# A change to a kernel

A Trainium2 kernel in Tile for eight cores. Each change is traced through the code before it is run; then its result is given, and at the end why.

## The inputs

From the reference program:

~~~python
kernel_name = 'mk_macaron_d1_jaxref_r4_8cde1e'
~~~

The reference program's inputs, by name, type and shape, before any split over the cores:

~~~text
L0_attn_x: bfloat16 [2, 2048, 256]
L0_attn_in_proj_w: bfloat16 [1024, 256]
L0_attn_conv_w: bfloat16 [512, 4]
L0_attn_conv_b: bfloat16 [512]
L0_attn_x_proj_w: bfloat16 [96, 512]
L0_attn_dt_proj_w: bfloat16 [512, 64]
L0_attn_dt_proj_b: bfloat16 [512]
L0_attn_A_log: bfloat16 [512, 16]
L0_attn_D: bfloat16 [512]
L0_attn_out_proj_w: bfloat16 [256, 512]
L0_attn_c_fc_w: bfloat16 [512, 256]
L0_attn_c_proj_w: bfloat16 [256, 512]
L0_ffn_gate_w: bfloat16 [8, 256]
L0_ffn_gate_b: bfloat16 [8]
L0_ffn_W1: bfloat16 [8, 256, 1024]
L0_ffn_b1: bfloat16 [8, 1024]
L0_ffn_W2: bfloat16 [8, 1024, 256]
L0_ffn_b2: bfloat16 [8, 256]
~~~

## The kernel

This version passes the check below. Parts that the changes do not touch are left out, as marked.

~~~python
from contextlib import ExitStack, contextmanager
import concourse.bass as bass
import concourse.tile as tile
from concourse import mybir
from concourse.kernels.custom_comms.mesh import (
    tile_mesh_allgather_device,
    tile_mesh_alltoall_device,
    tile_mesh_reducescatter_device,
)
BF = mybir.dt.bfloat16
F32 = mybir.dt.float32
U32 = mybir.dt.uint32
I32 = mybir.dt.int32
I16 = mybir.dt.int16
ALU = mybir.AluOpType
# ... lines 16 to 21 stand in the diff
RMS_EPS = 1.1920928955078125e-07
def input_shard_spec():
    q = ("core_b", "hbm")
    a = ("core_a", "core_b", "hbm")
# ... lines 26 to 36 left out
class K:
    def __init__(self, tc, ins, outs, es):
        self.tc, self.nc, self.ins, self.out = tc, tc.nc, ins, outs[0]
        self.cst = es.enter_context(tc.sbuf_pool(name="cst", bufs=1))
        self.keep = es.enter_context(tc.sbuf_pool(name="keep", bufs=1))
        self.st = es.enter_context(tc.sbuf_pool(name="st", bufs=3))
        self.dr = es.enter_context(tc.tile_pool(name="dr", bufs=1, space=bass.MemoryType.DRAM))
        self.pa = es.enter_context(tc.psum_pool(name="pa", bufs=4))
        self.pb = es.enter_context(tc.psum_pool(name="pb", bufs=4))
# ... lines 46 to 48 left out
    def ps(self, shape, dt=F32, pool=None):
        self.nt += 1
        if pool is None:
            return self.pa.tile(shape, dt, name=f"psa{self.nt}", tag="a")
        return pool.tile(shape, dt, name=f"psb{self.nt}", tag="b")
    def setup(self):
        nc, ins, c = self.nc, self.ins, self.cst
# ... lines 56 to 58 left out
        self.xin = c.tile([128, 4, 256], BF, name="xin")
        first = []
        for h in range(2):
            first.append(nc.sync.dma_start(out=self.xin[:, 2 * h:2 * h + 2, :],
# ... lines 63 to 67 left out
        nc.scalar.dma_start(out=self.gb[:], in_=ins["L0_ffn_gate_b"][:].unsqueeze(0).to_broadcast([128, 8]))
# ... lines 69 to 91 left out
        self.h128 = c.tile([128, NH], I16, name="h128")
# ... lines 93 to 96 left out
        self.idb = c.tile([128, 128], BF, name="idb")
# ... lines 98 to 124 left out
        self.part = [self.dr.tile([4096, 256], BF, name=f"part{i}") for i in range(2)]
# ... lines 126 to 140 left out
    def warm(self, n):
        p = self.ps([128, 512], pool=self.pb)
        for i in range(n):
            self.nc.tensor.matmul(p[:], self.idb[:], self.zero[:, 0:512], start=(i == 0), stop=(i == n - 1))
    def load_mamba(self):
        nc, ins = self.nc, self.ins
# ... lines 147 to 149 left out
        self.in_order(d, *self.first)
        self.w_small = small = self.stg.tile([128, 4, 5], BF, name="small")
        self.w_own = own = self.stg.tile([128, 18], BF, name="own")
        with nc.allow_non_contiguous_dma("small vectors"):
            ld.dma_start(out=small[:, :, 0:4], in_=ins["L0_attn_conv_w"].rearrange("(k p) c -> p k c", p=128))
            ld.dma_start(out=small[:, :, 4:5], in_=ins["L0_attn_conv_b"].rearrange("(k p o) -> p k o", p=128, o=1))
            ld.dma_start(out=own[:, 0:16], in_=ins["L0_attn_A_log"][:, :])
            ld.dma_start(out=own[:, 16:17], in_=ins["L0_attn_dt_proj_b"][:].unsqueeze(1))
            ld.dma_start(out=own[:, 17:18], in_=ins["L0_attn_D"][:].unsqueeze(1))
# ... lines 159 to 168 left out
    def setup_mamba(self):
        nc, c = self.nc, self.cst
        win, _, _, xpw, dtw, wo, cf, cp = self.w_win,\
            self.w_small,\
            self.w_own,\
# ... lines 174 to 182 left out
        p = self.ps([128, 4, 96], BF)
        for m in range(4):
            nc.tensor.transpose(p[:, m, :], xpw[:, m * 128:(m + 1) * 128], self.idb[0:96, 0:96])
        for lo, hi, to in ((0, 64, 0), (80, 96, 64), (64, 80, 80)):
            nc.scalar.copy(self.xpT[:, :, to:to + hi - lo], p[:, :, lo:hi])
# ... lines 188 to 193 left out
                [wo[:, k, j * 128:(j + 1) * 128] for j in range(4) for k in range(2)], "v")
        self.tr(self.cpT[:].rearrange("p j (a b) -> p (j a) b", a=2),
                [cp[:, k, j * 128:(j + 1) * 128] for j in range(4) for k in range(2)], "s")
        self.tr(self.cfT[:].rearrange("p k (a b) -> p (k a) b", a=4),
# ... lines 198 to 215 stand in the diff
        for k in range(4):
            if m == 0:
# ... lines 218 to 224 stand in the diff
            self.tr(self.WkT[:, m].rearrange("p a b c -> p (a b) c"),
                    [self.wk4[m][:, k, h * 128:(h + 1) * 128] for k in range(4) for h in range(2)],
                    "s" if m % 2 else "v")
    def after(self, inst, *others):
        for o in others:
            self.tc.add_manual_dep(
                inst.ins, o.ins.name,
                mybir.DependencyInfo(mybir.DependencyClass.Sync, mybir.DependencyReason.DATA),
                reason="start order")
    def in_order(self, inst, *others):
        for o in others:
            self.tc.add_manual_dep(
                inst.ins, o.ins.name,
                mybir.DependencyInfo(mybir.DependencyClass.NoSync, mybir.DependencyReason.SCHED_ONLY),
                reason="issue order")
    def zero_part(self, li, *others):
        dv = self.part[li][:, :].rearrange("(p r) d -> p (r d)", p=128)
        self.zeroed[li] = [self.nc.sync.dma_start(out=dv[:, j * 1024:(j + 1) * 1024], in_=self.zero[:])
                           for j in range(8)]
        for j, d in enumerate(self.zeroed[li]):
            self.after(d, others[min(j, len(others) - 1)])
    def stats(self, x, name):
        nc = self.nc
        n = x.shape[1]
        st = self.st.tile([128, n, 6], F32, name=f"{name}_st", tag=f"bnst{n}")
        mv = self.st.tile([128, n, 2], F32, name=f"{name}_mv", tag=f"bnmv{n}")
        for k in range(n):
            nc.vector.bn_stats(st[:, k, :], x[:, k, :])
        for k in range(n):
            nc.vector.bn_aggr(mv[:, k, :], st[:, k, :])
        return mv
    def rsqrt(self, out, v):
        nc = self.nc
        nc.scalar.activation(out, v, AF.Ln)
        nc.scalar.activation(out, out, AF.Exp, scale=-0.5)
    @contextmanager
    def scope(self, name, **pools):
        old = {k: getattr(self, k, None) for k in pools}
        with ExitStack() as es:
            for k, n in pools.items():
                setattr(self, k, es.enter_context(self.tc.sbuf_pool(name=f"{name}_{k}", bufs=n, reuse_waits="tile")))
            yield
        for k, v in old.items():
            setattr(self, k, v)
# ... lines 269 to 288 left out
    def route_stats(self, li, h, x):
        nc = self.nc
        mv = self.stats(x[:, 2 * h:2 * h + 2], f"m{li}{h}")
# ... lines 292 to 295 left out
    def route_shift(self, li, h, mv, rs):
        nc = self.nc
        gs = self.st.tile([128, 2, 8], F32, name=f"gs{li}{h}", tag="gs")
        for t in range(2):
            nc.vector.tensor_scalar(gs[:, t, :], self.ngs[:], mv[:, t, 0:1], rs[:, t, :], ALU.mult, ALU.mult)
        nc.vector.tensor_tensor(gs[:], gs[:], self.gb[:].unsqueeze(1).to_broadcast([128, 2, 8]), ALU.add)
        return gs
    def route_norm(self, li, h, x, mv, rs, eng):
        xnb = self.keep.tile([128, 2, 256], BF, name=f"xnb{li}{h}", tag=f"xnb{h}")
        def step(k):
            eng.tensor_scalar(xnb[:, k, :], x[:, 2 * h + k, :], mv[:, k, 0:1], rs[:, k, :],
                              ALU.subtract, ALU.mult)
        return xnb, [lambda k=k: step(k) for k in range(2)]
    def route_pick(self, li, h, lp, rs, gs, fill=()):
        nc, st = self.nc, self.st
        fill = list(fill)
        lg = st.tile([128, 2, 8], F32, name=f"lg{li}{h}", tag="lg")
        for t in range(2):
            nc.vector.scalar_tensor_tensor(lg[:, t, :], lp[:, t, :], rs[:, t, :], gs[:, t, :], ALU.mult, ALU.add)
        srt = st.tile([128, 2, 8], F32, name=f"srt{li}{h}", tag="srt")
        idx = st.tile([128, 2, 8], U32, name=f"idx{li}{h}", tag="idx")
# ... lines 317 to 322 left out
        ex = st.tile([128, 2, 8], F32, name=f"ex{li}{h}", tag="ex")
        nc.vector.tensor_tensor(ex[:], srt[:], srt[:, :, 0:1].to_broadcast([128, 2, 8]), ALU.subtract)
        nc.scalar.activation(ex[:], ex[:], AF.Exp)
        ri = self.keep.tile([128, 2, 2], F32, name=f"si{li}{h}", tag=f"si{h}")
# ... lines 327 to 329 left out
        z = st.tile([128, 2, 1], F32, name=f"z{li}{h}", tag="z")
        nc.vector.reduce_sum(z[:], ex[:], axis=AX.X)
        nc.vector.reciprocal(z[:], z[:])
        rp = self.keep.tile([128, 2, 2], F32, name=f"sp{li}{h}", tag=f"sp{h}")
        nc.vector.tensor_tensor(rp[:], ex[:, :, 0:2], z[:].to_broadcast([128, 2, 2]), ALU.mult)
        return ri, rp
    def route_send(self, li, items):
        tc, xd = self.tc, self.xd[li]
        sends = [(self.ri[li][:, h], r[0][:].rearrange("p k c -> p (k c)"), "R p c -> S p R c") for h, r, _ in items]
        sends += [(self.rp[li][:, h], r[1][:].rearrange("p k c -> p (k c)"), "R p c -> S p R c") for h, r, _ in items]
        sends += [(xd[h * 2048:(h + 1) * 2048, :], xnb[:], "R p k d -> S (R k p) d") for h, _, xnb in items]
        n = len(sends)
        with tc.collective(replica_groups=G8, shared_outs=[o for o, _, _ in sends], sems=n) as cc:
            inc = [cc.remote_dma_broadcast_einops(o, i, remote_sem=cc.sems[j], repeat=r)
                   for j, (o, i, r) in enumerate(sends)]
# ... lines 345 to 359 stand in the diff
        riv, rpv = [t[:].rearrange("p h (b q) (k c) -> p b h (q k) c", b=2, c=2) for t in (self.ri[li], self.rp[li])]
        def by_token(t):
            return t.rearrange("p (b h g) -> p b h g", b=2, h=2)
        def small(name, dt=F32, two=True):
# ... lines 364 to 366 left out
        M = small("M", BF)
        for c in range(2):
            nc.vector.tensor_scalar(by_token(M[:, c, :]), riv[:, :, :, :, c], self.ecol[:], None, ALU.is_equal)
        Mv = M[:].rearrange("p c g -> p (c g)")
        ct = self.ps([128, 2, 64])
        nc.tensor.matmul(ct[:, 0, :], self.ones[:], Mv, start=True, stop=True)
        nc.tensor.matmul(ct[:, 1, :], self.U[:], Mv, start=True, stop=True)
        self.warm(6)
        inc = small("inc")
        for c in range(2):
            blocks = ct[:, 0, c * 32:(c + 1) * 32]
            nc.vector.tensor_tensor_scan(inc[:, c, :], self.ones[:, 0:32], blocks, float(c * CAP), ALU.mult, ALU.add)
        pos = small("pos")
        nc.vector.tensor_tensor(pos[:].rearrange("p c g -> p (c g)"), ct[:, 1, :],
                                inc[:].rearrange("p c g -> p (c g)"), ALU.add)
        keep = small("kept")
        for c in range(2):
            nc.vector.scalar_tensor_tensor(keep[:, c, :], pos[:, c, :], float((c + 1) * CAP), M[:, c, :],
                                           ALU.is_le, ALU.mult)
        pr = small("pr")
        for c in range(2):
            nc.gpsimd.tensor_tensor(by_token(pr[:, c, :]), rpv[:, :, :, :, c], by_token(keep[:, c, :]), ALU.mult)
        prob = small("prob", two=False)
        nc.gpsimd.tensor_tensor(prob[:], pr[:, 0, :], pr[:, 1, :], ALU.add)
        sl = small("sl")
        nc.vector.tensor_tensor(sl[:], pos[:], keep[:], ALU.mult)
        slot = small("slot", I16, two=False)
        nc.vector.scalar_tensor_tensor(slot[:], sl[:, 0, :], -1.0, sl[:, 1, :], ALU.add, ALU.add)
        hi = small("hi", I16, two=False)
        nc.vector.tensor_single_scalar(hi[:], slot[:], 32640, ALU.bitwise_and)
# ... lines 397 to 404 stand in the diff
            nc.scalar.activation(R[:, sj, 0, :], oh[:, sj], AF.Copy, scale=self.iop[:])
            nc.gpsimd.tensor_tensor(R[:, sj, 1, :], oh[:, sj], self.blk[:, sj].unsqueeze(2).to_broadcast([128, 16, NH]),
                                    ALU.mult)
            nc.gpsimd.tensor_tensor(R[:, sj, 2, :], oh[:, sj], prob[:, sj].unsqueeze(2).to_broadcast([128, 16, NH]),
                                    ALU.mult)
        if li == 0:
            self.scale_taps(3)
        inv = self.ps([128, 3, NH])
        for j in range(4):
            ohl = wk.tile([128, 128, 8], BF, name=f"ohl{li}{j}", tag=f"ohl{j}")
            nc.vector.tensor_tensor(ohl[:], lo[:, j * 8:(j + 1) * 8].unsqueeze(1).to_broadcast([128, 128, 8]),
                                    lon[:], ALU.is_equal)
            for g in range(8):
                nc.tensor.matmul(inv[:].rearrange("p a b -> p (a b)"), ohl[:, :, g],
# ... lines 419 to 425 stand in the diff
        nc.vector.scalar_tensor_tensor(tokf[:], sv[:, 1, :], 128.0, sv[:, 0, :], ALU.mult, ALU.add)
        gi = wk.tile([128, NH], U32, name=f"gi{li}", tag="gi")
        nc.vector.tensor_scalar(gi[:], tokf[:], -128.0, 0.0, ALU.add, ALU.max)
        emp = wk.tile([128, NH], F32, name=f"emp{li}", tag="emp")
        nc.vector.tensor_scalar(emp[:], tokf[:], 128.0, 16384.0, ALU.is_lt, ALU.mult)
        si = wk.tile([128, NH], U32, name=f"si{li}", tag="si")
        nc.vector.scalar_tensor_tensor(si[:], tokf[:], -128.0, emp[:], ALU.add, ALU.max)
        xg = wk.tile([128, NH, 256], BF, name=f"xg{li}", tag="xg")
        ga = [nc.gpsimd.indirect_dma_start(out=xg[:, h, :], out_offset=None, in_=xd[:, :],
# ... lines 435 to 442 stand in the diff
            XT = rot.tile([128, 2, 256], BF, name=f"XT{li}_{ch}", tag="XT")
            p = self.ps([128, 2, 2, 128], BF)
            for s in range(2):
                for k in range(2):
                    nc.tensor.transpose(p[:, k, s, :], xg[:, ch * 2 + s, k * 128:(k + 1) * 128], self.idb[:])
            nc.vector.tensor_copy(XT[:], p[:].rearrange("p k s c -> p k (s c)"))
            return XT
        def hidden(ch, XT):
            hm = rot.tile([128, 8, 256], BF, name=f"hm{li}_{ch}", tag="hm")
            for f in range(8):
                p = self.ps([128, 256], pool=self.pb)
# ... lines 454 to 458 left out
                else:
                    nc.vector.tensor_scalar(hm[:, f, :], p[:], self.b1[:, f:f + 1], 0.0, ALU.add, ALU.max)
            return hm
        def rows(ch, hm):
            for s in range(2):
                h = ch * 2 + s
                pb2 = rot.tile([128, 256], BF, name=f"pb2{li}_{h}", tag="pb2")
                nc.scalar.activation(pb2[:], self.b2[:], AF.Copy, scale=sv[:, 2, h:h + 1])
                p = self.ps([128, 256])
# ... lines 468 to 470 left out
                yb = rot.tile([128, 256], BF, name=f"yb{li}_{h}", tag="yb")
                nc.vector.scalar_tensor_tensor(yb[:], p[:], sv[:, 2, h:h + 1], pb2[:], ALU.mult, ALU.add)
                sc = nc.gpsimd.indirect_dma_start(out=part[:, :],
# ... lines 474 to 478 left out
                self.scat.append(sc)
        XT = turn(0)
        for ch in range(NH // 2):
            hm = hidden(ch, XT)
            if ch + 1 < NH // 2:
                XT = turn(ch + 1)
# ... lines 485 to 512 stand in the diff
        self.hal = wk.tile([128, 2, 9, 6], BF, name="hal")
        nc.gpsimd.memset(self.hal[:, :, 0, :], 0.0)
        self.dt = wk.tile([128, 2048], F32, name="dt")
        self.BT = wk.tile([128, 2, 8, 16], BF, name="BT")
        self.D = [[], []]
        self.dtuT = wk.tile([128, 2, 8, 128], BF, name="dtuT")
# ... lines 519 to 554 stand in the diff
                              self.ha[h][:].rearrange("p (b q) c -> p b q c", b=2))
        hv = self.hal[:].rearrange("p b n c -> p (b n) c")
        nc.vector.tensor_copy(self.xh[:, :, h, 0:3].unsqueeze(1),
                              hv[:, bass.ds((self.pid // 4) * 9 + (self.q + 4 * h), 1), :]
                              .rearrange("p o (k c) -> p o k c", k=2))
    def gates_mm(self, h, m2):
        nc, xh = self.nc, self.xh
        p = self.ps([128, 2, 256], pool=self.pb)
        for m in range(2):
            for k in range(2):
                nc.tensor.matmul(p[:, m, :], self.WzT[:, 2 * m2 + m, k, :], xh[:, k, h, 3:259],
# ... lines 566 to 569 left out
    def project(self, h):
        nc, xh, us = self.nc, self.xh, self.us[h]
        for m in range(4):
            p = self.ps([128, 256])
            for j in range(4):
                for k in range(2):
                    nc.tensor.matmul(p[:], self.WkT[:, m, j, k, :], xh[:, k, h, j:j + 256],
# ... lines 577 to 579 left out
    def send(self, h):
        nc, tc, wk = self.nc, self.tc, self.wk
        us = self.us[h]
        p = self.ps([80, 256])
        for m in range(4):
            nc.tensor.matmul(p[:], self.xpT[:, m, 0:80], us[:, m, :], start=(m == 0), stop=(m == 3))
        xl = wk.tile([80, 256], BF, name=f"xl{h}")
        nc.vector.tensor_copy(xl[:], p[:])
        p = self.ps([128, 2, 16])
        for t in range(2):
            for m in range(4):
                nc.tensor.matmul(p[:, t, :], us[:, m, t * 128:(t + 1) * 128], self.xpT[:, m, 80:96],
                                 start=(m == 0), stop=(m == 3))
# ... lines 593 to 610 stand in the diff
            nc.tensor.matmul(p[:], self.dtT[:, 0, :], dlf[:, bass.ds(b1k + t2 * 512, 512)], start=True, stop=True)
            m = self.rot2.tile([128, 512], F32, name=f"spm{h}{t2}", tag="spm")
            nc.vector.tensor_scalar(m[:], p[:], self.dt_b, 30.0, ALU.add, ALU.min)
# ... lines 614 to 620 stand in the diff
        dtu = []
        for t2 in range(2):
            sl = slice(h * 1024 + t2 * 512, h * 1024 + (t2 + 1) * 512)
            p, m = self.sp[t2]
            nc.vector.scalar_tensor_tensor(self.dt[:, sl], p[:], self.dt_b, m[:], ALU.add, ALU.max)
# ... lines 626 to 637 stand in the diff
            nc.gpsimd.tensor_copy(self.BT[:, h].rearrange("p (r k) s -> p r (k s)", r=4),
                                  self.Ba[h][:, bass.ds(self.b4, 4), :])
        D = self.wk.tile([128, 8, 4, 32], BF, name=f"D{h}{sg}")
        nc.gpsimd.tensor_tensor(D[:], self.m32[:].unsqueeze(1).unsqueeze(1).to_broadcast([128, 8, 4, 32]),
# ... lines 642 to 652 stand in the diff
        if i == 0:
            self.dB[gr] = self.rot2.tile([128, 4, 8, 4, 32], BF, name=f"dB{gr}", tag="dB")
        D = self.D[h][sg]
        p = self.ps([128, 4, 4, 32])
        for c in range(4):
            nc.tensor.matmul(p[:, c], self.dtuT[32 * j:32 * j + 32, h, cq * 4 + c, :],
                             D[32 * j:32 * j + 32, cq * 4 + c, :, :], start=True, stop=True,
                             tile_position=(32 * j, 0))
        o, src = self.dB[gr][:, :, cq * 4:cq * 4 + 4, j, :], p[:].rearrange("p c s t -> p s c t")
        if split and j % 2:
            nc.vector.tensor_copy(o, src)
        else:
            nc.scalar.copy(o, src)
    def load_C(self, gr):
        nc, h, sg = self.nc, gr // 4, gr % 4
        Cb = self.Cb[gr] = self.rot2.tile([128, 4, 1024], BF, name=f"Cb{gr}", tag="Cb")
        for s in range(4):
            nc.sync.dma_start(out=Cb[:, s].rearrange("p (r t) -> p r t", r=4),
                              in_=self.cd[h][bass.ds(self.b4, 4), 4 * sg + s, :].unsqueeze(0)
                              .to_broadcast([128, 4, 256]))
    def collect(self, n, halves=(0, 1)):
        nc, h, s = self.nc, n // 16, n % 16
        if s == 0:
            self.yp[h] = [self.ps([128, 512], pool=self.pb) for _ in range(2)]
        if s == 1:
            urf = self.ur[h][:].rearrange("p r t -> p (r t)")
            for t2 in range(2):
                nc.tensor.matmul(self.yp[h][t2][:], self.idD[:], urf[:, bass.ds(self.b4 * 256 + t2 * 512, 512)],
                                 start=False, stop=False)
        for t2 in halves:
            nc.tensor.matmul(self.yp[h][t2][:], self.idb[:], self.g[n][:, t2 * 512:(t2 + 1) * 512],
                             start=(s == 0), stop=(s == 15))
            if s == 15:
                for r in range(2):
                    (nc.vector.tensor_copy if h and r else nc.scalar.copy)(
# ... lines 688 to 694 stand in the diff
        for n in range(32):
            h, s, gr, si = n // 16, n % 16, n // 4, n % 4
            if si == 0 and gr < 7:
                self.load_C(gr + 1)
            if n + 1 < 32 and n + 1 not in self.dA:
                self.decay(n + 1)
            H = self.rot4.tile([128, 1024], BF, name=f"H{n}", tag="H")
            g = self.g[n] = self.rot4.tile([128, 1024], BF, name=f"g{n}", tag="g")
            b = self.dB[gr][:, si].rearrange("p c j t -> p (c j t)")
            init = self.hl[:, s:s + 1] if h else 0.0
            for t2 in range(2 if n == 31 else 1):
# ... lines 706 to 712 stand in the diff
            if h == 0:
                nc.gpsimd.tensor_copy(self.hl[:, s:s + 1], H[:, 1023:1024])
            if gr < 7:
                for i in ((0, 1, 2), (3, 4, 5), (6, 7), ())[si]:
                    self.inputs(gr + 1, i)
# ... lines 718 to 725 left out
    def back_gate(self, h):
        nc = self.nc
        yz = self.yz = self.wk.tile([128, 4, 256], BF, name=f"yz{h}", tag="yz")
        for t in range(2):
            sl = slice(t * 128, t * 128 + 128)
            nc.vector.tensor_tensor(yz[:, :, sl], self.yr[h][:, bass.ds(self.b4, 4), sl], self.zs[h][:, :, sl],
                                    ALU.mult)
    def pair(self, h, w, dt=F32):
        if h:
            return [self.ps([128, w], dt) for _ in range(2)]
        p = self.ps([128, 2, w], dt)
# ... lines 737 to 744 left out
    def back_turn(self, h, x2):
        nc, wk = self.nc, self.wk
        xb = wk.tile([128, 2, 256], BF, name=f"xb{h}", tag="xb")
        hT = self.hT = wk.tile([128, 2, 256], BF, name=f"hT{h}", tag="hT")
        for t in range(2):
            nc.vector.tensor_tensor(xb[:, t], x2[:, 2 * h + t], self.po[t][:], ALU.add)
        pT = self.pair(h, 256, BF)
        for t in range(2):
            for k in range(2):
                nc.tensor.transpose(pT[t][:, k * 128:(k + 1) * 128], xb[:, t, k * 128:(k + 1) * 128], self.idb[:])
# ... lines 755 to 757 left out
            else:
                nc.scalar.copy(o, src)
        for t in range(2):
            nc.vector.tensor_tensor(x2[:, 2 * h + t], x2[:, 2 * h + t], self.po[t][:], ALU.add)
    def back_stats(self, h, x1, x2):
        nc = self.nc
        x1, x2 = x1[:, 2 * h:2 * h + 2], x2[:, 2 * h:2 * h + 2]
        nc.gpsimd.tensor_tensor(x1, x1, x2, ALU.add)
        self.mvr = self.stats(x2, f"r{h}")
    def back_scale(self, h):
        nc, mv = self.nc, self.mvr
        ms = self.ms = self.st.tile([128, 2, 1], F32, name=f"rms{h}", tag="rms")
        nc.vector.tensor_tensor(ms[:], mv[:, :, 0:1], mv[:, :, 0:1], ALU.mult)
        nc.vector.scalar_tensor_tensor(ms[:], ms[:], RMS_EPS, mv[:, :, 1:2], ALU.add, ALU.add)
        nc.vector.reciprocal(ms[:], ms[:])
    def back_up(self, h, e2):
# ... lines 774 to 776 left out
        p = self.ps([128, 2, 256])
# ... lines 778 to 783 left out
        nc.vector.tensor_tensor(self.hd[:, 2 * e2:2 * e2 + 2, :], r[:], r[:], ALU.mult)
# ... lines 785 to 791 left out
    def back_add(self, h, x1):
        for t in range(2):
            x = x1[:, 2 * h + t]
            self.nc.vector.scalar_tensor_tensor(x, self.po[t][:], self.ms[:, t, :], x, ALU.mult, ALU.add)
    def run(self):
        nc, tc = self.nc, self.tc
        nc.scalar.preload_act_table_set("natural_log_exp_and_others")
        x1 = self.keep.tile([128, 4, 256], F32, name="x1")
        x2 = self.keep.tile([128, 4, 256], F32, name="x2")
        xo = self.keep.tile([128, 4, 256], BF, name="xo")
        E = mybir.EngineType
        with tc.manual_schedule(engines={E.PE, E.Activation, E.DVE}):
            self.setup()
            with self.scope("ld", stg=1, wk=1):
                self.load_mamba()
                x = self.xin
# ... lines 808 to 813 left out
                      self.route_pick(0, 1, lp[1], sv[1][1], gs[1], nm[0][1])]
                self.warm(8)
                for f in nm[1][1]:
# ... lines 817 to 843 stand in the diff
        for m2 in range(2):
            self.gates_mm(1, m2)
        self.send(0)
# ... lines 847 to 850 left out
        nc.scalar.preload_act_table_set("natural_log_exp_and_others")
        self.steps_a(0)
        self.send(1)
# ... lines 854 to 865 stand in the diff
            r["n"], fs = self.route_norm(1, 0, x1, *r["s"], nc.gpsimd)
            for f in fs:
                f()
        def shift():
            r["g"] = self.route_shift(1, 0, *r["s"])
        def turn():
            r["t"] = self.route_logits(1, 0, x1)
        def logits():
            r["l"] = self.route_mm(1, r["t"])
        def both(*fs):
            def f():
                for g in fs:
# ... lines 878 to 888 stand in the diff
            23: both(lambda: self.back_stats(0, x1, x2), lambda: self.back_scale(0)),
            24: lambda: self.back_up(0, 0),
            25: lambda: self.back_up(0, 1),
            26: lambda: self.back_down(0),
            27: lambda: self.back_add(0, x1),
            28: both(turn, stats),
            29: both(logits, shift),
        })
        self.warm(7)
# ... lines 898 to 900 left out
        self.back_turn(1, x2)
        self.back_stats(1, x1, x2)
# ... lines 903 to 906 left out
        self.back_add(1, x1)
        xT = self.route_logits(1, 1, x1)
        lp = self.route_mm(1, xT)
        self.warm(6)
        sv = self.route_stats(1, 1, x1)
        xnb, fs = self.route_norm(1, 1, x1, *sv, nc.gpsimd)
# ... lines 913 to 916 left out
    def gather_out(self, xo):
        nc, tc = self.nc, self.tc
        xa = [self.wk.tile([128, 8, 512], BF, name=f"xa{h}") for h in range(2)]
        with tc.collective(replica_groups=G8, shared_outs=[x[:] for x in xa], sems=2) as cc:
            inc = [cc.remote_dma_broadcast_einops(xa[h][:], xo[:, 2 * h:2 * h + 2, :].rearrange("p k d -> p (k d)"),
                                                  remote_sem=cc.sems[h], repeat="R p c -> S p R c") for h in range(2)]
            for h in range(2):
                cc.wait_inc(cc.sems[h], inc[h], acquire=[xa[h][:]])
        for h in range(2):
            for b in range(2):
                nc.sync.dma_start(
                    out=self.out[b, h * 1024:(h + 1) * 1024, :].rearrange("(q k p) d -> p (q k) d", p=128, k=2),
                    in_=xa[h][:, b * 4:(b + 1) * 4, :].rearrange("p q (k d) -> p (q k) d", k=2))
# ... lines 930 to 932 left out
~~~

## The check

Each version is built for the chip and then run in the instruction-level simulator with its race detector on. The run must end, and the outputs must be finite and agree with the reference within bounds. A version can fail by a data race, a semaphore race, a deadlock, NaN or inf, wrong values, a read of memory that it has not written, or a refusal by the build. The simulator fills memory that was never written with NaN and refuses most reads of bytes that still belong to an earlier tile. Tile gives a tile its slot at its first write; tiles of one tag take their slots in the order in which the code first writes them, while other ready work may be reordered; a deadlock over slots is found when the kernel is built.

## Change 1, to the kernel above

~~~diff
--- before.py
+++ after.py
@@ -16,6 +16,7 @@
 AF = mybir.ActivationFunctionType
 AX = mybir.AxisListType
 G8 = [list(range(8))]
+FRONT = [(0, 1), (0, 0), (1, 1), (1, 0)]
 CAP = 640
 NH = 10
 LN_EPS = 1e-5
@@ -198,18 +199,20 @@
                 [cf[:, j, k * 128:(k + 1) * 128] for k in range(2) for j in range(4)], "v")
     def scale_small(self):
         nc, c = self.nc, self.cst
-        small, own = self.w_small, self.w_own
+        small = self.w_small
         self.sm = c.tile([128, 4, 5], F32, name="sm")
         self.in_order(nc.gpsimd.tensor_copy(self.sm[:], small[:]), self.sent)
+        self.wk4 = {}
+    def scale_own(self):
+        nc, c = self.nc, self.cst
         so = c.tile([128, 18], F32, name="so")
-        self.in_order(nc.gpsimd.tensor_copy(so[:], own[:]), self.sent)
+        nc.gpsimd.tensor_copy(so[:], self.w_own[:])
         self.dt_b = so[:, 16:17]
         self.A = c.tile([128, 16], F32, name="A")
         nc.scalar.activation(self.A[:], so[:, 0:16], AF.Exp)
         nc.gpsimd.tensor_scalar(self.A[:], self.A[:], -1.0, None, ALU.mult)
         self.idD = c.tile([128, 128], BF, name="idD")
         nc.gpsimd.tensor_scalar(self.idD[:], self.idb[:], so[:, 17:18], None, ALU.mult)
-        self.wk4 = []
     def scale_taps(self, m):
         nc, win = self.nc, self.w_win
         w = self.stg.tile([128, 4, 256], BF, name=f"wk4_{m}")
@@ -218,7 +221,7 @@
                 nc.gpsimd.tensor_scalar(w[:, k, :], win[:, m, :], self.sm[:, m, k:k + 1], None, ALU.mult)
             else:
                 nc.scalar.activation(w[:, k, :], win[:, m, :], AF.Copy, scale=self.sm[:, m, k:k + 1])
-        self.wk4.append(w)
+        self.wk4[m] = w
     def setup_taps(self):
         self.WkT = self.cst.tile([128, 4, 4, 2, 128], BF, name="WkT")
         for m in range(4):
@@ -345,15 +348,6 @@
             self.sent = cc.last_trigger
             for j in range(n):
                 cc.wait_inc(cc.sems[j], inc[j], acquire=[sends[j][0]])
-    def experts(self, li, x, out, then=None):
-        with self.scope(f"moe{li}", ewk=1, erot=3):
-            self.expert_rows(li)
-            p = self.combine(li)
-            if then:
-                for i in range(2):
-                    self.residual(p, i, x, out)
-                then()
-        return p
     def expert_rows(self, li):
         nc, tc, wk, rot = self.nc, self.tc, self.ewk, self.erot
         xd = self.xd[li]
@@ -397,8 +391,8 @@
         lo = small("lo", I16, two=False)
         nc.vector.tensor_single_scalar(lo[:], slot[:], 127, ALU.bitwise_and)
         oh = wk.tile([128, 32, NH], BF, name=f"oh{li}", tag="oh")
-        nc.vector.tensor_tensor(oh[:], hi[:].unsqueeze(2).to_broadcast([128, 32, NH]),
-                                self.h128[:].unsqueeze(1).to_broadcast([128, 32, NH]), ALU.is_equal)
+        ohi = nc.vector.tensor_tensor(oh[:], hi[:].unsqueeze(2).to_broadcast([128, 32, NH]),
+                                      self.h128[:].unsqueeze(1).to_broadcast([128, 32, NH]), ALU.is_equal)
         R = wk.tile([128, 32, 3, NH], BF, name=f"R{li}", tag="R")
         for j in range(2):
             sj = slice(16 * j, 16 * j + 16)
@@ -419,7 +413,7 @@
                                  R[:, j * 8 + g].rearrange("p a b -> p (a b)"),
                                  start=(j + g == 0), stop=(j * 8 + g == 31))
         if li:
-            self.warm(8)
+            self.warm(16)
         sv = wk.tile([128, 3, NH], F32, name=f"sv{li}", tag="sv")
         nc.vector.tensor_copy(sv[:], inv[:])
         tokf = wk.tile([128, NH], F32, name=f"tokf{li}", tag="tokf")
@@ -435,8 +429,10 @@
                                            in_offset=bass.IndirectOffsetOnAxis(ap=gi[:, h:h + 1], axis=0))
               for h in range(NH)]
         if li == 0:
-            self.zero_part(0, *ga)
+            self.zero_part(0, ohi, ohi, ohi, *ga)
             self.setup_mamba()
+            self.scale_own()
+            self.scale_taps(0)
         part = self.part[li]
         self.scat = []
         def turn(ch):
@@ -485,28 +481,26 @@
             rows(ch, hm)
         if li == 0:
             self.setup_taps()
-    def combine(self, li):
-        nc, tc, wk = self.nc, self.tc, self.ewk
-        rcv = [wk.tile([128, 8, 2, 256], BF, name=f"rcv{li}_{i}", tag=f"rcv{i}") for i in range(2)]
-        pv = self.part[li][:, :].rearrange("(h s k p) d -> h s k p d", h=2, s=8, k=2)
-        with tc.collective(replica_groups=G8, shared_outs=[r[:] for r in rcv], sems=2) as cc:
+    def combine(self, li, order, warm):
+        nc, tc = self.nc, self.tc
+        rcv = [self.keep.tile([128, 8, 256], BF, name=f"rcv{li}_{i}", tag=f"rcv{i}") for i in range(4)]
+        pv = self.part[li][:, :].rearrange("(h s k p) d -> h k s p d", h=2, s=8, k=2)
+        with tc.collective(replica_groups=G8, shared_outs=[r[:] for r in rcv], sems=4) as cc:
             inc = []
-            for i in range(2):
-                inc.append(cc.remote_dma_broadcast_einops(rcv[i][:], pv[i], remote_sem=cc.sems[i],
-                                                          rearrange="R S k p d -> S p R k d"))
+            for i, (h, k) in enumerate(order):
+                inc.append(cc.remote_dma_broadcast_einops(rcv[i][:], pv[h, k], remote_sem=cc.sems[i],
+                                                          rearrange="R S p d -> S p R d"))
                 self.after(cc.last_trigger, *self.scat)
-            for i in range(2):
+            for i in range(4):
                 cc.wait_inc(cc.sems[i], inc[i], acquire=[rcv[i][:]])
-        p = [self.ps([128, 512], pool=self.pb) for _ in range(2)]
-        for i in range(2):
+        self.warm(warm)
+        def total(i, x, out):
+            h, k = order[i]
+            p = self.ps([128, 256], pool=self.pb)
             for r in range(8):
-                nc.tensor.matmul(p[i][:], self.idb[:], rcv[i][:, r].rearrange("p k d -> p (k d)"),
-                                 start=(r == 0), stop=(r == 7))
-        return p
-    def residual(self, p, i, x, out):
-        self.nc.vector.scalar_tensor_tensor(out[:, 2 * i:2 * i + 2, :].rearrange("p k d -> p (k d)"), p[i][:], 0.5,
-                                            x[:, 2 * i:2 * i + 2, :].rearrange("p k d -> p (k d)"),
-                                            ALU.mult, ALU.add)
+                nc.tensor.matmul(p[:], self.idb[:], rcv[i][:, r], start=(r == 0), stop=(r == 7))
+            nc.vector.scalar_tensor_tensor(out[:, 2 * h + k, :], p[:], 0.5, x[:, 2 * h + k, :], ALU.mult, ALU.add)
+        return total
     def mamba_tiles(self):
         nc, wk = self.nc, self.wk
         self.xh = wk.tile([128, 2, 2, 259], BF, name="xh")
@@ -519,36 +513,47 @@
         self.us = [wk.tile([128, 8, 256], BF, name=f"us{h}") for h in range(2)]
         self.zs = [wk.tile([128, 4, 256], BF, name=f"zs{h}") for h in range(2)]
         self.ur = [wk.tile([128, 8, 256], BF, name=f"ur{h}") for h in range(2)]
-        self.dl = [wk.tile([64, 8, 256], BF, name=f"dl{h}") for h in range(2)]
+        self.dl = [self.keep.tile([128, 8, 256], BF, name=f"dl{h}", tag=f"rcv{2 + h}") for h in range(2)]
         self.Ba = [wk.tile([128, 8, 32], F32, name=f"Ba{h}") for h in range(2)]
         self.cd = [self.dr.tile([8, 16, 256], BF, name=f"cd{h}") for h in range(2)]
         self.hl = wk.tile([128, 16], BF, name="hl")
-        self.ys = wk.tile([128, 8, 256], BF, name="ys")
+        self.ys = self.keep.tile([128, 8, 256], BF, name="ys", tag="rcv1")
         nc.gpsimd.memset(self.ys[:], 0.0)
-    def norm(self, h, x1, x2):
+    def norm(self, h, t, x1, between=()):
         nc, wk = self.nc, self.wk
-        x1, x2 = x1[:, 2 * h:2 * h + 2], x2[:, 2 * h:2 * h + 2]
-        mv = self.stats(x1, f"n{h}")
-        w = self.st.tile([128, 2, 2, 1], F32, name=f"nw{h}", tag="nw")
-        nc.vector.tensor_scalar(w[:, 0], mv[:, :, 1:2], LN_EPS, None, ALU.add)
-        nc.vector.tensor_scalar(w[:, 1], mv[:, :, 1:2], 1.0 + RMS_EPS, RMS_EPS * LN_EPS, ALU.mult, ALU.add)
+        b = 2 * h + t
+        st = self.st.tile([128, 6], F32, name=f"n{b}_st", tag="nst")
+        mv = wk.tile([128, 2], F32, name=f"n{b}_mv")
+        w = wk.tile([128, 2], F32, name=f"nw{b}")
+        nc.vector.bn_stats(st[:], x1[:, b, :])
+        for f in between:
+            f()
+        nc.vector.bn_aggr(mv[:], st[:])
+        nc.vector.tensor_scalar(w[:, 0:1], mv[:, 1:2], LN_EPS, None, ALU.add)
+        nc.vector.tensor_scalar(w[:, 1:2], mv[:, 1:2], 1.0 + RMS_EPS, RMS_EPS * LN_EPS, ALU.mult, ALU.add)
         self.rsqrt(w[:], w[:])
-        xm = self.xm[h] = wk.tile([128, 2, 256], BF, name=f"xm{h}", tag=f"xm{h}")
+        self.nw[b] = mv, w
+    def scaled(self, h, t, x1):
+        nc, b = self.nc, 2 * h + t
+        mv, w = self.nw[b]
+        xm = self.xm[b] = self.wk.tile([128, 256], BF, name=f"xm{b}")
+        nc.vector.tensor_scalar(xm[:], x1[:, b, :], mv[:, 0:1], w[:, 1:2], ALU.subtract, ALU.mult)
+    def normed(self, h, x1, x2):
+        for b in (2 * h, 2 * h + 1):
+            mv, w = self.nw[b]
+            self.nc.gpsimd.tensor_scalar(x2[:, b, :], x1[:, b, :], mv[:, 0:1], w[:, 0:1], ALU.subtract, ALU.mult)
+    def turn(self, h, t):
+        nc, tc, wk, xm, xh = self.nc, self.tc, self.wk, self.xm[2 * h + t], self.xh
+        p = self.ps([128, 2, 128], BF)
         for k in range(2):
-            nc.vector.tensor_scalar(xm[:, k, :], x1[:, k, :], mv[:, k, 0:1], w[:, 1, k, :], ALU.subtract, ALU.mult)
-        for k in range(2):
-            nc.gpsimd.tensor_scalar(x2[:, k, :], x1[:, k, :], mv[:, k, 0:1], w[:, 0, k, :], ALU.subtract, ALU.mult)
-    def turn(self, h):
-        nc, tc, wk, xm, xh = self.nc, self.tc, self.wk, self.xm[h], self.xh
-        p = self.ps([128, 2, 2, 128], BF)
-        for t in (1, 0):
-            for k in range(2):
-                nc.tensor.transpose(p[:, k, t, :], xm[:, t, k * 128:(k + 1) * 128], self.idb[:])
-        hs = wk.tile([128, 6], BF, name=f"hs{h}")
-        nc.scalar.copy(hs[:].rearrange("p (k c) -> p k c", k=2), p[:, :, 1, 125:128])
-        nc.vector.tensor_copy(xh[:, :, h, 3:259], p[:].rearrange("p k t c -> p k (t c)"))
-        ha = self.ha[h] = wk.tile([128, 8, 6], BF, name=f"ha{h}")
-        tile_mesh_allgather_device(tc, ha[:], hs[:], "R p c -> S p R c", replica_groups=G8)
+            nc.tensor.transpose(p[:, k, :], xm[:, k * 128:(k + 1) * 128], self.idb[:])
+        if t:
+            hs = wk.tile([128, 6], BF, name=f"hs{h}")
+            nc.scalar.copy(hs[:].rearrange("p (k c) -> p k c", k=2), p[:, :, 125:128])
+        nc.vector.tensor_copy(xh[:, :, h, 3 + t * 128:131 + t * 128], p[:])
+        if t:
+            ha = self.ha[h] = wk.tile([128, 8, 6], BF, name=f"ha{h}")
+            tile_mesh_allgather_device(tc, ha[:], hs[:], "R p c -> S p R c", replica_groups=G8)
     def halo(self, h):
         nc = self.nc
         nc.vector.tensor_copy(self.hal[:, :, 4 * h + 1:4 * h + 5, :],
@@ -593,18 +598,18 @@
         bt = wk.tile([128, 32], F32, name=f"bt{h}")
         nc.vector.tensor_copy(bt[:], p[:].rearrange("p t s -> p (t s)"))
         ur, dl, Ba, cd = self.ur[h], self.dl[h], self.Ba[h], self.cd[h]
-        with tc.collective(replica_groups=G8, shared_outs=[ur[:], dl[:], Ba[:], cd[:, :, :]], sems=4) as cc:
-            n = [cc.remote_dma_broadcast_einops(dl[:], xl[0:64, :], remote_sem=cc.sems[0], repeat="R p t -> S p R t"),
+        with tc.collective(replica_groups=G8, shared_outs=[ur[:], dl[0:64], Ba[:], cd[:, :, :]], sems=4) as cc:
+            n = [cc.remote_dma_broadcast_einops(dl[0:64], xl[0:64, :], remote_sem=cc.sems[0], repeat="R p t -> S p R t"),
                  cc.remote_dma_broadcast_einops(Ba[:], bt[:], remote_sem=cc.sems[1], repeat="R p t -> S p R t"),
                  cc.remote_dma_broadcast_einops(ur[:], us[:], remote_sem=cc.sems[2], rearrange="R p S t -> S p R t"),
                  cc.remote_dma_broadcast_einops(cd[:, :, :], xl[64:80, :], remote_sem=cc.sems[3],
                                                 repeat="R p t -> S R p t")]
-            for i, o in enumerate((dl[:], Ba[:], ur[:], cd[:, :, :])):
+            for i, o in enumerate((dl[0:64], Ba[:], ur[:], cd[:, :, :])):
                 cc.wait_inc(cc.sems[i], n[i], acquire=[o])
     def steps_a(self, h):
         nc = self.nc
         b1k = self.b4 * 256
-        dlf = self.dl[h][:].rearrange("p r t -> p (r t)")
+        dlf = self.dl[h][0:64].rearrange("p r t -> p (r t)")
         self.sp = []
         for t2 in range(2):
             p = self.ps([128, 512])
@@ -614,7 +619,7 @@
             nc.scalar.activation(m[:], m[:], AF.Exp)
             nc.scalar.activation(m[:], m[:], AF.Ln, bias=1.0)
             self.sp.append((p, m))
-    def steps_b(self, h, then=None):
+    def steps_b(self, h):
         nc = self.nc
         b1k = self.b4 * 256
         urf = self.ur[h][:].rearrange("p r t -> p (r t)")
@@ -626,12 +631,12 @@
             dtu.append(self.rot2.tile([128, 512], BF, name=f"dtu{h}{t2}", tag="dtu"))
             nc.vector.tensor_tensor(dtu[t2][:], self.dt[:, sl], urf[:, bass.ds(b1k + t2 * 512, 512)], ALU.mult)
         for t2 in range(2):
+            if h == 0:
+                self.decay(0, (t2,))
             p = self.ps([128, 4, 128], BF)
             for c in range(4):
                 nc.tensor.transpose(p[:, c, :], dtu[t2][:, c * 128:(c + 1) * 128], self.idb[:])
-            nc.scalar.copy(self.dtuT[:, h, t2 * 4:(t2 + 1) * 4, :], p[:])
-            if then:
-                then(t2)
+            (nc.scalar.copy if h or t2 == 0 else nc.vector.tensor_copy)(self.dtuT[:, h, t2 * 4:(t2 + 1) * 4, :], p[:])
     def diag(self, h, sg):
         nc = self.nc
         if sg == 0:
@@ -642,11 +647,13 @@
                                 self.BT[:, h, :, 4 * sg:4 * sg + 4].unsqueeze(3).to_broadcast([128, 8, 4, 32]),
                                 ALU.mult)
         self.D[h].append(D)
-    def decay(self, n):
+    def decay(self, n, halves=None):
         h, s = n // 16, n % 16
-        dA = self.rot.tile([128, 1024], F32, name=f"dA{n}", tag="dA")
-        self.nc.scalar.activation(dA[:], self.dt[:, h * 1024:(h + 1) * 1024], AF.Exp, scale=self.A[:, s:s + 1])
-        self.dA[n] = dA
+        if n not in self.dA:
+            self.dA[n] = self.rot.tile([128, 1024], F32, name=f"dA{n}", tag="dA")
+        for lo, hi in [(t2 * 512, t2 * 512 + 512) for t2 in halves] if halves else [(0, 1024)]:
+            self.nc.scalar.activation(self.dA[n][:, lo:hi], self.dt[:, h * 1024 + lo:h * 1024 + hi], AF.Exp,
+                                      scale=self.A[:, s:s + 1])
     def inputs(self, gr, i, split=False):
         nc = self.nc
         h, sg, cq, j = gr // 4, gr % 4, i // 4, i % 4
@@ -688,7 +695,7 @@
                         self.ys[:, bass.ds(self.b4 + 2 * t2 + r, 1), :].rearrange("p r t -> p (r t)"),
                         self.yp[h][t2][:, r * 256:(r + 1) * 256])
         if s == 15 and 1 in halves:
-            yr = self.yr[h] = self.wk.tile([128, 8, 256], BF, name=f"yr{h}", tag="yr")
+            yr = self.yr[h] = self.keep.tile([128, 8, 256], BF, name=f"yr{h}", tag="rcv0")
             tile_mesh_alltoall_device(self.tc, yr[:], self.ys[:], replica_groups=G8)
     def scan(self, hooks):
         nc = self.nc
@@ -706,7 +713,7 @@
                 sl = slice(t2 * 512, t2 * 512 + 512) if n == 31 else slice(0, 1024)
                 sc = nc.vector.tensor_tensor_scan(H[:, sl], self.dA[n][:, sl], b[:, sl], H[:, 511:512] if t2 else init,
                                                   ALU.mult, ALU.add)
-                (nc.vector if n in (3, 6, 9, 12, 15, 30, 31) else nc.gpsimd).tensor_tensor(
+                (nc.vector if n in (3, 6, 15, 30, 31) else nc.gpsimd).tensor_tensor(
                     g[:, sl], H[:, sl], self.Cb[gr][:, si, sl], ALU.mult)
             if n == 5:
                 self.zero_part(1, sc)
@@ -817,27 +824,38 @@
                     f()
                 self.route_send(0, [(h, rt[h], nm[h][0]) for h in range(2)])
                 self.scale_small()
-                for m in range(3):
+                for m in (1, 2):
                     self.scale_taps(m)
-                p = self.experts(0, self.xin, x1)
+                with self.scope("moe0", ewk=1, erot=3):
+                    self.expert_rows(0)
+                    total = self.combine(0, FRONT, 12)
             with self.scope("mb", wk=1, rot=3, rot2=2, rot4=5):
-                self.mamba(p, x1, x2)
+                self.mamba(total, x1, x2)
             with self.scope("fin", wk=1):
-                self.experts(1, x1, xo, lambda: self.gather_out(xo))
-    def mamba(self, p, x1, x2):
+                with self.scope("moe1", ewk=1, erot=3):
+                    self.expert_rows(1)
+                    total = self.combine(1, [(0, 0), (0, 1), (1, 0), (1, 1)], 10)
+                    for i in range(4):
+                        total(i, x1, xo)
+                    self.gather_out(xo)
+    def mamba(self, total, x1, x2):
         nc = self.nc
         self.zp, self.ha, self.yr, self.yp, self.dA, self.dB, self.Cb, self.g = {}, {}, {}, {}, {}, {}, {}, {}
-        self.xm = {}
+        self.xm, self.nw = {}, {}
         self.mamba_tiles()
-        self.residual(p, 0, self.xin, x1)
-        self.norm(0, x1, x2)
-        self.turn(0)
+        for i, (h, t) in enumerate(FRONT):
+            total(i, self.xin, x1)
+            if i:
+                last = FRONT[i - 1]
+                self.norm(h, t, x1, [lambda: self.scaled(*last, x1)])
+                self.turn(*last)
+            else:
+                self.norm(h, t, x1)
         for m2 in range(2):
             self.gates_mm(0, m2)
-        self.residual(p, 1, self.xin, x1)
-        self.norm(1, x1, x2)
+        self.scaled(*FRONT[3], x1)
         self.halo(0)
-        self.turn(1)
+        self.turn(*FRONT[3])
         for m2 in range(2):
             self.gates_act(0, m2)
         self.project(0)
@@ -854,12 +872,13 @@
         self.load_C(0)
         for sg in range(4):
             self.diag(0, sg)
-        def units(t2):
-            for i in range(4):
-                self.inputs(0, 4 * t2 + i, split=True)
-            if t2 == 0:
-                self.decay(0)
-        self.steps_b(0, units)
+        for sg in range(2):
+            self.diag(1, sg)
+        self.steps_b(0)
+        for h in range(2):
+            self.normed(h, x1, x2)
+        for i in range(8):
+            self.inputs(0, i, split=True)
         r = {}
         def stats():
             r["s"] = self.route_stats(1, 0, x1)
@@ -878,11 +897,10 @@
                     g()
             return f
         self.scan({
-            2: lambda: self.diag(1, 0),
-            5: lambda: self.diag(1, 1),
-            8: both(lambda: self.diag(1, 2), lambda: self.steps_a(1)),
+            4: lambda: self.diag(1, 2),
+            7: lambda: self.diag(1, 3),
+            8: lambda: self.steps_a(1),
             9: lambda: self.steps_b(1),
-            11: lambda: self.diag(1, 3),
             20: lambda: self.back_gate(0),
             21: lambda: self.back_out(0),
             22: lambda: self.back_turn(0, x2),
~~~

### Trace

1. Hunks in order.
 - `FRONT` lists the four (half, block) pairs.
 - `scale_small` is split; `scale_own` now makes `so`, `dt_b`, `A`, `idD`. `wk4` becomes a dict.
 - `experts` is removed and inlined in `run`.
 - `ohi` names the one-hot instruction; `warm(16)` replaces 8.
 - `zero_part(0, ohi, ohi, ohi, *ga)`, then `setup_mamba`, `scale_own`, `scale_taps(0)`.
 - `combine` uses four `keep` tiles, tags `rcv0`..`rcv3`, and four semaphores; `total` replaces `residual`.
 - `dl` moves to `rcv2`/`rcv3`, `ys` to `rcv1`, `yr` to `rcv0`.
 - `norm`, `scaled`, `normed`, `turn` work per block.
 - `send` and `steps_a` use `dl[0:64]`; `steps_b` takes halves of `decay(0)`.
 - Two products move to GpSimd (n = 9, 12); `diag(1, *)` moves earlier.

2. Weights. Who writes `sm`, `so`, `A`, `idD` before use? `scale_small` still writes `sm` and sets `self.wk4 = {}` before `scale_taps(1)` and `(2)`. `scale_taps(3)` comes inside `expert_rows` at li = 0 and `scale_taps(0)` after `setup_mamba`, so keys 1, 2, 3, 0 all exist when `setup_taps` reads `self.wk4[m]` for m = 0..3. A list would have needed the old order; the dict does not. `dt_b` is first printed as read in `steps_a`, `A` in `decay`, `idD` in `collect`, all in the mamba part. The stage pool `stg` belongs to scope "ld", which is still open. The dropped `in_order` to `self.sent` was only a scheduling edge; the read of `w_own` still depends on its loads.

3. Zeroing. `others` has 3 + 10 entries, so DMAs 0..2 wait on `ohi`, and 3..7 on `ga[0]`..`ga[4]`. Is anything still using `part[0]` at that point? It has no earlier printed user. The link from scatter to zeroing is in lines 474 to 478, left out and unchanged; both touch the same tile in any case, so Tile tracks the overlap.

4. `combine` indices. `pv` is now h, k, s, p, d over rows (h s k p) = 2·8·2·128 = 4096. `pv[h, k]` is [8, 128, 256]; the pattern `"R S p d -> S p R d"` gives [128, 8, 256], the shape of `rcv`. `total` writes `out[:, 2 * h + k, :]`. For i = 0 in `FRONT`, (0, 1) goes to block 1; i = 3, (1, 0), to block 2. This matches the old half i, block k. In moe1 the order gives blocks 0, 1, 2, 3. Eight matmuls of 256 fp32 columns fill 1 KiB of one bank, with start on r = 0 and stop on r = 7.

5. Tag `rcv1`: `mamba_tiles` traces the memset of `ys` before `total(1)` is traced reading `rcv0_1`. Can this wait for ever, or overwrite the data? With one buffer, `ys` gets its slot at its first write, after the release of `rcv0_1`, which depends on all its accessors, the later `total(1)` matmuls included. The memset is on GpSimd, which is not among `engines={E.PE, E.Activation, E.DVE}`, so other ready Pool work may go ahead of it. Does `total(1)` need Pool work behind that memset? It needs `rcv0_1`, sent by `combine`, traced earlier, and its residual is on DVE. No cycle arises, and the slot handover orders the accesses.

6. Tags `rcv2` and `rcv3`: `send(0)` first writes `dl[0]`, which waits for `total(2)`; `send(1)` waits for `total(3)`. Both totals precede `gates_mm(0, 0)` on PE, and `send` is later. A remote core writes this slot, so is the destination known to be free? `shared_outs` lists `dl[0:64]`, and the collective's ready signal to peers hangs on that output's slot. Only partitions 0..63 are written; `steps_a` reads `self.dl[h][0:64]` and nothing reads 64..127, so the old `rcv` bytes there are never seen.

7. Tags `rcv0` and `rcv1` later. First writes run `rcv0_0`, `yr0` (n = 15), `yr1` (n = 31), `rcv1_0`. `back_gate(0)` at hook 20 reads `yr0` before n = 31; the old tag `yr` with one buffer had the same succession. `rcv1_1` follows the last alltoall read of `ys`; `rcv1_2` and `rcv1_3` follow `steps_a`. All are traced before moe1.

8. Space. Each `rcv` is 8·256·2 = 4096 B, 16 KiB in `keep`. The moe scopes lose two tiles of 8192 B; mb loses `dl` 8192, `ys` 4096, `yr` 4096. Both balance exactly. `xm` is 4·512 against 2·1024 B. Eight small tiles `mv` and `w` at 32 B padded add 256 B. Growth is small.

9. The front loop, run by hand. i = 0: total block 1, `norm(0, 1)`. i = 1: total block 0, `norm(0, 0, [scaled(0, 1)])`, `turn(0, 1)`, which sends `hs0`. i = 2: block 3, `scaled(0, 0)`, `turn(0, 0)`. i = 3: block 2, `scaled(1, 1)`, `turn(1, 1)`, which sends `hs1`. Then come `gates_mm(0, ·)`, `scaled(1, 0)`, `halo(0)`, `turn(1, 0)`. The lambda over `last` is called at once, so late binding does no harm. `nw[b]` is set before each `scaled`. Columns 3..130 and 131..258 of `xh` are both filled before `gates_mm(0, ·)` and `project`. The halo columns 0..2 are written before `project(0)`. DVE stalls in `halo(0)` only on the first allgather, sent by every core two turns earlier.

10. PSUM. In `turn` at t = 1, ScalarE reads `p[:, :, 125:128]` and VectorE reads the same bank. The Trainium skill's PSUM page says that reads by two engines of one bank and quadrant collide too; Tile serializes same-bank pairs of two engines within a tensor, which closes it. Tag b sees warm, four totals, then two gate tiles over four slots, each total read at once by DVE. Tag a in `steps_b` and `inputs` rotates, with copies traced after each tile.

11. `normed` writes `x2` after `steps_b(0)`. `x1` is not altered until `back_stats` at hook 23, and `x2` is first read at hook 22 in `back_turn`. `mv` and `w` are uniquely named tiles in the mb `wk`, so they survive until then. GpSimd touches SBUF only.

12. `decay(0, (0,))` and `(1,)` write halves 0..511 and 512..1023 of one `dA[0]`. The preceding loop writes both halves of `dt`. `scan` at n = 0 calls `decay(1)`, because key 1 is absent; scan 0 then reads a full `dA[0]`. `inputs(0, i)` for i = 0..7 now follows both `dtuT` copies, and `dB[0]` is made at i = 0.

13. `diag(1, 0)` and `(1, 1)` read `Ba[1]`, filled by `send(1)` traced earlier; hooks 4 and 7 append entries 2 and 3. Group 4 inputs begin while n = 12, and group 7 while n = 24, so `D[1][sg]` exists. Moving g for n = 9 and 12 to GpSimd uses SBUF operands only; `collect` orders on `g[n]`.

14. Weighing: no fault follows from the printed lines. The riskiest new access is the `ys` memset over the slot of `rcv0_1`, traced before its readers. It is closed by the release depending on every accessor and by Pool lying outside the manual schedule. The shared slot of `dl` under remote writes comes next, closed by `shared_outs`. The forecast is a pass, with some doubt over the left-out lines.

Verdict before the run: it passes the check (chance of passing: 79 in 100).

### Result

The version passed the check.

## Why change 1 passed

A near version deadlocked:

~~~text
concourse.bass_interp.DeadlockException: Deadlock detected!
Core 0, ins I-996, BassTilePoolBoundary (release boundary of pool moe0_ewk) from kernel.py::266 deadlocked waiting for instruction I-1111, InstMatmult from kernel.py::501 to complete in instruction I-996
Core 0, ins I-996, BassTilePoolBoundary (release boundary of pool moe0_ewk) from kernel.py::266 deadlocked waiting for instruction I-1086, InstMatmult from kernel.py::501 to complete in instruction I-996
Core 0, ins I-996, BassTilePoolBoundary (release boundary of pool mo
~~~

From that version to this one (the hunks that bear on the fault; 2 others are left out):

~~~diff
--- before.py
+++ after.py
@@ -483,6 +483,6 @@
             self.setup_taps()
     def combine(self, li, order, warm):
-        nc, tc, wk = self.nc, self.tc, self.ewk
-        rcv = [wk.tile([128, 8, 256], BF, name=f"rcv{li}_{i}", tag=f"rcv{i}") for i in range(4)]
+        nc, tc = self.nc, self.tc
+        rcv = [self.keep.tile([128, 8, 256], BF, name=f"rcv{li}_{i}", tag=f"rcv{i}") for i in range(4)]
         pv = self.part[li][:, :].rearrange("(h s k p) d -> h k s p d", h=2, s=8, k=2)
         with tc.collective(replica_groups=G8, shared_outs=[r[:] for r in rcv], sems=4) as cc:
@@ -514,9 +514,9 @@
         self.zs = [wk.tile([128, 4, 256], BF, name=f"zs{h}") for h in range(2)]
         self.ur = [wk.tile([128, 8, 256], BF, name=f"ur{h}") for h in range(2)]
-        self.dl = [wk.tile([64, 8, 256], BF, name=f"dl{h}") for h in range(2)]
+        self.dl = [self.keep.tile([128, 8, 256], BF, name=f"dl{h}", tag=f"rcv{2 + h}") for h in range(2)]
         self.Ba = [wk.tile([128, 8, 32], F32, name=f"Ba{h}") for h in range(2)]
         self.cd = [self.dr.tile([8, 16, 256], BF, name=f"cd{h}") for h in range(2)]
         self.hl = wk.tile([128, 16], BF, name="hl")
-        self.ys = wk.tile([128, 8, 256], BF, name="ys")
+        self.ys = self.keep.tile([128, 8, 256], BF, name="ys", tag="rcv1")
         nc.gpsimd.memset(self.ys[:], 0.0)
     def norm(self, h, t, x1, between=()):
~~~

The riskiest place is the hand-over from the first expert block to the mamba block. `total(i, self.xin, x1)` now runs inside `mamba`, after `with self.scope("moe0", ewk=1, erot=3)` has closed, and its matmuls read `rcv[i]`. The line that keeps this right is `rcv = [self.keep.tile([128, 8, 256], BF, ...)]`: the `keep` pool outlives `moe0`, so closing `moe0_ewk` waits for no total.

In the near version `rcv` came from `wk = self.ewk`. Its message shows the release boundary of pool `moe0_ewk` waiting for `InstMatmult` I-1111 and I-1086 from line 501. Counted through the hunk headers, which are the same on both sides, line 501 is the matmul in `total`, and it is traced after that boundary. PE, Activation and DVE follow the written order (`manual_schedule`), and the totals are interleaved there with mamba work such as `turn`, which writes tiles of the pool opened after the boundary. The message prints the boundary's wait for the later matmuls. That the mamba instructions ahead of them waited in turn for the boundary is inferred, since the cut message does not print the return edge.

The other differing lines printed here hand the `rcv` slots on to `dl` and `ys`; the diff of change 1 does the same for `yr`. Each successor's first write follows the last total on its slot, or, like the `ys` memset on GpSimd, waits for it without holding anything that total needs.

On a chip. No chip run of this version is shown, and a pass in the simulator leaves that open.

The trace in hindsight. The forecast was right. The trace passed over the deciding place: step 4 checked indices, shapes and the PSUM size, and step 5 the `ys` slot; no step asked whether closing `moe0_ewk` waits for totals traced after it. Step 1 merely listed "four `keep` tiles".

Step 8's sums hold: the two old `dl` tiles are 4096 B each, 8192 B together, and the new `w` tiles are among its eight small tiles. Step 13 is inexact: only `diag(1, 0)` reads `Ba[1]`, under `if sg == 0:`; `diag(1, 1)` reads the copy in `self.BT`. Step 1 is inexact too: `normed` works on a half, both of its blocks, and not per block.

Step 5's reason that other ready Pool work may go ahead agrees with what the check says of reordering, and the pass settles that the memset does not deadlock. Step 3 leans on left-out lines 474 to 478.

To carry over. When a reader of a scoped pool's tile moves past the end of that scope, check that the tile's pool outlives the scope; otherwise the pool's release boundary waits for later instructions that may themselves wait for the boundary.
